# A change to a kernel

A Trainium2 kernel in raw Bass. Each change is traced through the code before it is run; then its result is given, and at the end why.

## The inputs

The reference program's inputs, by name, type and shape:

~~~text
x: float32 [4, 256, 256]
fside_BxS2xS2_0: float32 [4, 256, 256]
ctx_1024: float32 [4, 256, 128]
mask_BxS2_bf1: bool [4, 256]
L0_ffn_w1: float32 [704, 256]
L0_ffn_w2: float32 [704, 256]
L0_ffn_w3: float32 [256, 704]
L1_xattn_Wq: float32 [256, 2048]
L1_xattn_Wk: float32 [128, 1024]
L1_xattn_Wv: float32 [128, 1024]
L1_xattn_Wo: float32 [2048, 256]
L1_ffn_router_weight: float32 [8, 256]
L1_ffn_sh_gate: float32 [1024, 256]
L1_ffn_sh_up: float32 [1024, 256]
L1_ffn_sh_down: float32 [256, 1024]
L1_ffn_r_gate: float32 [128, 256]
L1_ffn_r_up: float32 [128, 256]
L1_ffn_r_down: float32 [256, 128]
~~~

## The kernel

This version passes the check below. Parts that the changes do not touch are left out, as marked.

~~~python
from contextlib import ExitStack
import concourse.bass as bass
from concourse import mybir
F32 = mybir.dt.float32
F32R = mybir.dt.float32r
BF16 = mybir.dt.bfloat16
U8 = mybir.dt.uint8
ALU = mybir.AluOpType
ACT = mybir.ActivationFunctionType
AX = mybir.AxisListType
P = 128
NB, T, D = 4, 256, 256
NT, ND = T // P, D // P
I = 128
H, DH = 16, 128
PAIRS = H // 2
BIT = 704
BIT_FULL = BIT // P
BIT_REST = BIT - BIT_FULL * P
BIT_CHUNKS = BIT_FULL + 1
INTER, ROUTED = 1024, 128
FFN = INTER + ROUTED
FFN_CHUNKS = FFN // P
# ... lines 24 to 29 left out
ATT_UNITS = 2 * PAIRS
# ... lines 31 to 46 left out
def build(nc, x_in, gu_in, guT_in, ctx_in, ctxT_in, mask_in, w12T_in, w3T_in, wqT_in, wkT_in,
          wvT_in, wo_in, routerT_in, gateT_in, upT_in, downT_in, out):
    with ExitStack() as ctx:
# ... lines 50 to 53 left out
        bank = {n: ctx.enter_context(nc.psum_tensor("bank_" + n, [P, 512], F32))
                for n in ("qa", "s0", "s1", "pt", "u", "o", "x0", "x1")}
# ... lines 56 to 58 left out
        def at_once(b):
            return FFN_CHUNKS - LATE[b]
        def ffn_chunk(b, p):
            n = at_once(b)
            return FFN_CHUNKS - 1 if p == n - 1 else p if p < n else p - 1
# ... lines 64 to 66 left out
        def ffn_lo_count(b, p):
            return (FFN_CHUNKS - 1) * b + (p + 1 if p < at_once(b) else p)
        PREP_BANKS = ("qa", "o", "s0", "s1", "qa", "o", "x1", "u", "qa", "o", "x1", "o", "s1", "pt", "x1", "o")
        def spread_place(b, s, i):
            if s == 1:
                return bank["x1"], i * P
            return (bank[("x0", "x1")[i]], 0) if b == 0 else (bank["x0"], i * D)
        def q_roots_count(b, i):
            return i + 1 if b == 0 else b + 2
        def wscale_bank(b):
            return bank["s1" if b == 0 else "x1"]
        def prep_bank(k):
            return bank[PREP_BANKS[k]]
        PREP_ORDER = (0, 2, 1, 3) + tuple(range(4, 2 * PAIRS))
        def prep_before(k):
            return max([j + 1 for j in range(k) if PREP_BANKS[j] == PREP_BANKS[k]], default=0)
        with ExitStack() as raw:
            wq_raw = sb("wq_raw", [P, H, D], F32, raw)
            wo_raw = sb("wo_raw", [P, H, D], F32, raw)
            gate_raw = sb("gate_raw", [P, ND, FFN], F32, raw)
            up_raw = sb("up_raw", [P, ND, FFN], F32, raw)
            down_raw = sb("down_raw", [P, FFN_CHUNKS, D], F32, raw)
        a_lo = sb("a_lo", [P, H, ND, P], F32R)
        c_lo = sb("c_lo", [P, H, D], F32R)
        gate_lo = sb("gate_lo", [P, ND, FFN], F32R)
        up_lo = sb("up_lo", [P, ND, FFN], F32R)
        down_lo = sb("down_lo", [P, FFN_CHUNKS, D], F32R)
        c_hi = sb("c_hi", [P, H, D], F32R)
# ... lines 95 to 97 left out
        down_hi = sb("down_hi", [P, FFN_CHUNKS, D], F32R)
        RAW, HI, LO = (gate_raw, up_raw, down_raw), (gate_hi, up_hi, down_hi), (gate_lo, up_lo, down_lo)
# ... lines 100 to 103 left out
        w3 = sb("w3", [P, BIT_CHUNKS, D], F32R)
        ident = sb("ident", [P, P])
        ones = sb("ones", [P, P])
        half_exp = sb("half_exp", [P, 2, NB, ND])
        x = sb("x", [P, NB, NT, D])
# ... lines 109 to 115 left out
        xn = sb("xn", [P, NT, D])
        xt_hi = sb("xt_hi", [P, ND, T], F32R)
        xt_lo = sb("xt_lo", [P, ND, T], F32R)
        gu = sb("gu", [P, 2, D])
        cx = sb("cx", [P, 2, I])
        cxT = sb("cxT", [P, T])
        qw = sb("qw", [P, 4, D])
        amax0 = sb("amax0", [P, 2, NB, ND])
        ratio0 = sb("ratio0", [P, 2, NB, ND])
        root0 = sb("root0", [P, 2, NB, ND])
        lnq_stats = sb("lnq_stats", [P, NB, NT, 6])
        lnq_mv = sb("lnq_mv", [P, NB, NT, 2])
        lnq_rstd = sb("lnq_rstd", [P, NB, NT])
# ... lines 129 to 135 left out
        qT = sb("qT", [P, 4, D], BF16)
        wscale = sb("wscale", [P, D])
        hs = sb("hs", [P, NT, D])
        act1 = hs[:, :, I:2 * I]
        cx_hi = sb("cx_hi", [P, 2, I], F32R)
        cx_lo = sb("cx_lo", [P, 2, I], F32R)
        cxT_hi = sb("cxT_hi", [P, T], F32R)
        cxT_lo = sb("cxT_lo", [P, T], F32R)
# ... lines 144 to 155 left out
        with ExitStack() as first:
            w3_raw = sb("w3_raw", [P, 8, D], F32, first)
            w12_raw = sb("w12_raw", [P, ND, 2 * BIT], F32, first)
            sb("unused", [P, BIT_CHUNKS, D], F32, first)
            wkT = sb("wkT", [P, PAIRS, P], F32, first)
            wvT = sb("wvT", [P, PAIRS, P], F32, first)
        qa_hi = sb("qa_hi", [P, 2, 2 * T], F32R)
        qa_lo = sb("qa_lo", [P, 2, 2 * T], F32R)
        ut_hi = sb("ut_hi", [P, T], F32R)
        prob = sb("prob", [P, 2, NT, T])
        act_raw = sb("act_raw", [P, 3, T])
        act_hi = sb("act_hi", [P, 3, T], F32R)
        act_lo = sb("act_lo", [P, 3, T], F32R)
        sig = sb("sig", [P, 3, T])
        pt_hi = sb("pt_hi", [P, 2, T], F32R)
        pt_lo = sb("pt_lo", [P, 2, T], F32R)
        yt_hi = sb("yt_hi", [P, ND, T], F32R)
        yt_lo = sb("yt_lo", [P, ND, T], F32R)
        ut_lo = sb("ut_lo", [P, T], F32R)
        S = {}
        for n in """consts x0_in x_in mask_in gu_in guT_in cx_in w12_in0 w12_in1 w3_in wk_in wv_in router_in out_done
                    abs_done gamma_mm gamma_inv bit_r12 bit_q12 bit_r3 bit_q3 w12_ready w3_ready
                    prep_mm prep_hi prep_lo ffn_w_hi ffn_w_lo router_hi router_lo
# ... lines 179 to 182 left out
                    q_prod q_wscale q_hs q_tanh q_act q_out q_x dve_self
                    bit_mm bit_sig bit_prod bit_hi bit_lo bit_y bit_x
                    ctx_hi ctx_lo mask_row
                    qa0_mm qa0_h qa0_l qa_mm qa_h qa_l s_mm s_min s_exp s_inv s_norm t_mm t_h t_l u_mm u_h u_l o_mm
                    att_x route_mm route_d route_sig route_w
                    ffn_mm ffn_sig ffn_prod ffn_hi ffn_lo ffn_lo_last ffn_y shared_x routed_x ffn_x""".split():
# ... lines 189 to 206 left out
        def _(sp):
# ... lines 208 to 240 left out
            def ternary_weights():
                for k in range(ND):
                    sp.dma_start(w12_raw[:, k, :], w12T_in[k * P:(k + 1) * P]).then_inc(S[f"w12_in{k}"], 16)
                sp.dma_start(w3_raw[:, 0:BIT_FULL, :], w3T_in[0:BIT_FULL * P].rearrange("(c p) d -> p c d", p=P)
                             ).then_inc(S["w3_in"], 16)
                sp.dma_start(w3_raw[0:BIT_REST, BIT_FULL, :], w3T_in[BIT_FULL * P:BIT]).then_inc(S["w3_in"], 16)
# ... lines 247 to 249 left out
            for b in range(1, NB):
# ... lines 251 to 256 left out
            for u in range(FFN_LOADS):
                which, half = u // 2, u % 2
                n = FFN_CHUNKS * D // 2
                src = ((gateT_in, upT_in)[which][half * P:(half + 1) * P, :] if which < 2 else
                       downT_in.rearrange("(p c) d -> p (c d)", p=P)[:, half * n:(half + 1) * n])
                sp.dma_start(ffn_part(u, RAW, 2), src).then_inc(S[f"ffn_w{u}"], 16)
            for b in range(NB - 1):
                expert_weights(b + 1)
                mask(b + 1)
                if b + 2 < NB:
# ... lines 267 to 269 left out
            store(NB - 2)
            store(NB - 1)
            sp.wait_ge(S["out_done"], 16 * NB)
        @block.tensor
        def _(pe):
            def split_mm(out_ap, w_hi, w_lo, r_hi, r_lo, start, stop):
                passes = [(w_hi, r_hi), (w_hi, r_lo), (w_lo, r_hi)]
                passes = [(w, r) for w, r in passes if w is not None and r is not None]
                for n, (w, r) in enumerate(passes):
                    last = pe.matmul(out_ap, w, r, start=start and n == 0, stop=stop and n == len(passes) - 1,
                                     skip_group_check=True)
                return last
            def turn_xn(b, kind, dst):
                for t in range(NT):
                    pe.wait_ge(S[kind + "_xn"], NT * b + t + 1)
                    for k in range(ND):
                        last = pe.transpose(dst[:, k * T + t * P:k * T + (t + 1) * P],
# ... lines 287 to 297 left out
            def q_spread(b, s):
                for i in range(2):
                    pe.wait_ge(*(S["q_root"], b + 1) if s else (S["q_roots"], q_roots_count(b, i)))
                    columns = [root0[:, i, b, k:k + 1] for k in range(ND)] if s == 0 else [sis[:, i:i + 1]]
                    dst, at = spread_place(b, s, i)
                    for j, column in enumerate(columns):
                        last = pe.matmul(dst[:, at + j * P:at + (j + 1) * P], column.to_broadcast([P, P]), ident[:, :],
                                         start=True, stop=True)
                    last.then_inc(S["q_spread"], 1)
            def q_spread_weight_scales(b, s):
                pe.wait_ge(S["q_scales"], 2 * b + s + 1)
                if b > 0 and s == 0:
                    pe.wait_ge(S["q_bf_w"], b + 1)
                if b == 0 and s == 1:
                    pe.wait_ge(S["prep_lo"], 4)
                for j in (2, 3):
                    last = pe.matmul(wscale_bank(b)[:, (j - 2) * P:(j - 1) * P],
                                     qscale[:, s, j:j + 1].to_broadcast([P, P]), ident[:, :], start=True, stop=True)
                last.then_inc(S["q_wspread"], 1)
            def q_turn_rounded(b, s):
                pe.wait_ge(S["q_rounded"], 2 * b + s + 1)
                if b == 0:
                    pe.wait_ge(S["q0_rounded_w"], s + 1)
                if s == 0:
                    for j in range(4):
                        dst = bank["x0"] if j < 2 else bank["x1"]
                        for k in range(ND):
                            last = pe.transpose(dst[:, k * 256 + (j % 2) * P:k * 256 + (j % 2 + 1) * P],
                                                qw[:, j, k * P:(k + 1) * P], ident[:, :])
                else:
                    for j in range(4):
                        last = pe.transpose(bank["x0"][:, j * P:(j + 1) * P], qw[:, j, 0:I], ident[:, :])
                last.then_inc(S["q_turned"], 1)
            def q_product(b, s):
                if b > 0:
                    q_spread_weight_scales(b, s)
                pe.wait_ge(S["q_bf"], 2 * b + s + 1)
                if s == 0:
                    pe.wait_ge(S["q_bf_w"], b + 1)
                for t in range(NT):
                    if s == 0:
                        for k in range(ND):
                            last = pe.matmul(bank["x0"][:, t * D:(t + 1) * D], qT[:, k, t * P:(t + 1) * P],
                                             qT[:, 2 + k, :], start=(k == 0), stop=(k == ND - 1))
                    else:
                        last = pe.matmul(bank["x0"][:, t * D:(t + 1) * D], qT[:, 0, t * P:(t + 1) * P],
                                         qT[:, 1, :], start=True, stop=True)
                last.then_inc(S["q_prod"], 1)
            def q_turn_act(b):
                pe.wait_ge(S["q_act"], b + 1)
                for t in range(NT):
                    last = pe.transpose(bank["x0"][:, t * P:(t + 1) * P], act1[:, t, :], ident[:, :])
                last.then_inc(S["q_xt"], 1)
            def q_piece(n, b):
                if n == 0:
                    q_spread(b, 0)
                elif n == 1:
                    q_turn_rounded(b, 0)
                elif n == 2:
                    q_product(b, 0)
                elif n == 3:
                    q_turn_act(b)
                elif n == 4:
                    q_spread(b, 1)
                elif n == 5:
                    q_turn_rounded(b, 1)
                elif n == 6:
                    q_product(b, 1)
            def bit_up(b, c):
                if c == 0:
                    pe.wait_ge(S["lnb_hi"], b + 1)
                    pe.wait_ge(S["lnb_lo"], b + 1)
                if c >= 3:
                    pe.wait_ge(S["bit_prod"], BIT_CHUNKS * b + c - 2)
                dst = bit_bank(c)
                if c < BIT_FULL:
                    sides = ((0, c * P), (T, BIT + BIT_REST + c * P))
                else:
                    sides = ((0, BIT_FULL * P),)
                first = True
                for at, col in sides:
                    for k in range(ND):
                        w = w12[:, k, col:col + P]
                        last = split_mm(dst[:, at:at + T], w, None, xt_hi[:, k, :], xt_lo[:, k, :], first, k == ND - 1)
                        first = False
                last.then_inc(S["bit_mm"], 1)
            def bit_down(b, c):
                if c == 0:
# ... lines 386 to 398 stand in the diff
                    pe.transpose(bank[free][:, 0:P], ident[:, :], ident[:, :])
            def bit_turn(b):
                turn_xn(b, "lnb", bank["x0"]).then_inc(S["lnb_t"], 1)
            def bit_layer(b, between=None, begun=0):
                for c in range(begun, BIT_CHUNKS + 2):
                    if c < BIT_CHUNKS:
                        bit_up(b, c)
                    if begun == 0 and c >= BIT_CHUNKS:
                        keep_busy(*((3, "s1"), (4, "pt"))[c - BIT_CHUNKS])
                    if c >= 2:
                        bit_down(b, c - 2)
                    if between is not None:
                        between(c)
            def att_turn(b):
                turn_xn(b, "lna", bank["x0"]).then_inc(S["lna_t"], 1)
            def queries(b, h):
                p = h // 2
                if h % 2 == 0 and p >= 1:
                    pe.wait_ge(S["qa_l"], PAIRS * b + p)
                dst = bank["qa"][:, (h % 2) * T:(h % 2 + 1) * T]
                for k in range(ND):
                    last = split_mm(dst, a_hi[:, h, k, :], a_lo[:, h, k, :], xt_hi[:, k, :], xt_lo[:, k, :],
                                    k == 0, k == ND - 1)
                if h % 2 == 1:
                    last.then_inc(S["qa_mm"], 1)
            def first_queries():
                for k in range(ND):
                    last = split_mm(bank["u"][:, 0:T], a_hi[:, 0, k, :], a_lo[:, 0, k, :], xt_hi[:, k, :],
                                    xt_lo[:, k, :], k == 0, k == ND - 1)
# ... lines 428 to 444 stand in the diff
                if h >= 1:
                    pe.wait_ge(S["t_l"], H * b + h)
                for t in range(NT):
                    for s in range(2):
                        last = pe.transpose(bank["pt"][:, s * T + t * P:s * T + (t + 1) * P],
# ... lines 450 to 468 stand in the diff
                    turn_probs(b, h)
                    if h + 4 < H:
                        queries(b, h + 4)
                    if h + 2 < H:
                        scores(b, h + 2)
                    if beside is not None:
                        beside(h, 0)
                    if h >= 1:
                        project(b, h - 1)
                    mix(b, h)
                    if beside is not None:
                        beside(h, 1)
            def ffn_turn(b):
                turn_xn(b, "lnf", bank["x0"]).then_inc(S["lnf_t"], 1)
            def route(b):
                pe.wait_ge(S["router_hi"], 1)
                pe.wait_ge(S["router_lo"], 1)
                for t in range(NT):
                    for k in range(ND):
                        cols = slice(t * P, (t + 1) * P)
                        last = split_mm(bank["x1"][:, t * NR:(t + 1) * NR], yt_hi[:, k, cols], yt_lo[:, k, cols],
                                        router_hi[:, k, :], router_lo[:, k, :], k == 0, k == ND - 1)
                last.then_inc(S["route_mm"], 1)
            def ffn_up(b, p):
                if 3 <= p < at_once(b):
                    pe.wait_ge(S["ffn_prod"], FFN_CHUNKS * b + p - 2)
                elif p >= at_once(b) + len(LATE_BANKS[b]):
                    pe.wait_ge(S["ffn_prod"], FFN_CHUNKS * b + p - len(LATE_BANKS[b]) + 1)
                elif p >= at_once(b):
                    pe.wait_ge(*(S["qa_l"], PAIRS * (b + 2)) if ffn_bank(b, p) is bank["qa"] else (S["lna_lo"], b + 2))
                dst, c = ffn_bank(b, p), ffn_chunk(b, p)
                first = True
                for at, w_hi, w_lo in ((0, gate_hi, gate_lo), (T, up_hi, up_lo)):
                    for k in range(ND):
                        cols = slice(c * P, (c + 1) * P)
                        last = split_mm(dst[:, at:at + T], w_hi[:, k, cols], w_lo[:, k, cols], yt_hi[:, k, :],
                                        yt_lo[:, k, :], first, k == ND - 1)
                        first = False
                last.then_inc(S["ffn_mm"], 1)
# ... lines 508 to 525 stand in the diff
                pe.wait_ge(S["ffn_w_lo"], FFN_UNITS)
                if not last:
                    pe.wait_ge(S["bit_prod"], BIT_CHUNKS * (b + 1) + 5)
                dst, first = ffn_bank(b, 0), True
                for y, halves in ((yt_hi, 2), (yt_lo, 1)):
                    if y is yt_lo:
                        pe.wait_ge(S["lnf_lo"], b + 1)
                    for at, weights in ((0, (gate_hi, gate_lo)), (T, (up_hi, up_lo))):
                        for k in range(ND):
                            for w in weights[:halves]:
                                last_mm = pe.matmul(dst[:, at:at + T], w[:, k, 0:P], y[:, k, :], start=first,
                                                    stop=(y is yt_lo and k == ND - 1), skip_group_check=True)
                                first = False
                last_mm.then_inc(S["ffn_mm"], 1)
            def ffn_layer(b, last):
                if not last:
                    if b > 0:
                        pe.wait_ge(S["ffn_x"], b)
                    route(b)
                n = at_once(b)
                for c in range(n + 2):
                    if not last and c == 1:
                        pe.wait_ge(S["bit_prod"], BIT_CHUNKS * (b + 2))
                    if 1 <= c < n:
                        ffn_up(b, c)
                    if last and c == ROUTE_LATE:
                        if b > 0:
                            pe.wait_ge(S["ffn_x"], b)
                        route(b)
                    if not last and c == ATT_TURN:
                        pe.wait_ge(S["bit_x"], b + 2)
                        att_turn(b + 1)
                    if c >= 2:
                        ffn_down(b, c - 2)
                    if not last and c == ATT_QUERIES:
                        pe.wait_ge(S["lna_hi"], b + 2)
                        pe.wait_ge(S["lna_lo"], b + 2)
                        queries(b + 1, 0)
                        queries(b + 1, 1)
                    if not last and c == ATT_SCORES[b]:
                        pe.wait_ge(S["ffn_prod"], FFN_CHUNKS * b + n - 2)
                        pe.wait_ge(S["ctx_lo"], b + 2)
                        scores(b + 1, 0)
                    if b + 2 < NB and c == n - 2:
                        q_turn_xn(b + 2)
                    if not last and c == ATT_SCORES[b] + 1:
                        pe.wait_ge(S["ffn_prod"], FFN_CHUNKS * b + n - 1)
                        scores(b + 1, 1)
                        queries(b + 1, 2)
                        queries(b + 1, 3)
            Q_STEPS = {(0, 1): 0, (5, 0): 1, (5, 1): 2, (8, 0): 3, (9, 1): 4, (11, 1): 5, (12, 0): 6}
            def batch(b, last):
                def beside(h, part):
                    if not last and (h, part) in Q_STEPS:
                        q_piece(Q_STEPS[h, part], b + 1)
                    if b > 0:
                        n = at_once(b - 1)
                        if (h, part) in LATE_UP[b - 1]:
                            ffn_up(b - 1, n + LATE_UP[b - 1][h, part])
                        if (h, part) in LATE_DOWN[b - 1]:
                            ffn_down(b - 1, n + LATE_DOWN[b - 1][h, part])
                    if not last and (h, part) == (14, 1):
                        bit_turn(b + 1)
                    if not last and (h, part) == (15, 1):
                        pe.wait_ge(S["s_min"], H * (b + 1))
                        bit_up(b + 1, 0)
                attention(b, beside)
                if not last:
                    pe.wait_ge(S["t_l"], H * (b + 1))
                else:
                    ffn_down(b - 1, FFN_CHUNKS - 2)
                project(b, H - 1)
                if not last:
                    bit_up(b + 1, 1)
                    if b > 0:
                        ffn_down(b - 1, FFN_CHUNKS - 1)
                    bit_up(b + 1, 2)
                    bit_down(b + 1, 0)
                    bit_layer(b + 1, lambda c: ffn_turn(b) if c == 4 else ffn_begin(b) if c == 5 else None, begun=3)
                else:
                    ffn_up(b - 1, FFN_CHUNKS - 1)
                    ffn_turn(b)
                    ffn_down(b - 1, FFN_CHUNKS - 1)
                    ffn_begin(b, last)
                ffn_layer(b, last)
            def prep_unit(k):
                if k == 3:
                    pe.wait_ge(S["q_wscale"], 1)
                u = PREP_ORDER[k]
                p = u // 2
                pe.wait_ge(S[("wq", "wo")[u % 2] + str(p * WQ_LOADS // PAIRS)], 16)
                if u < 2:
                    pe.wait_ge(S[("wk_in", "wv_in")[u]], 16)
                if prep_before(k):
                    pe.wait_ge(S["prep_lo"], prep_before(k))
                dst = prep_bank(k)
                for j in range(2):
                    raw = (wq_raw, wo_raw)[u % 2][:, 2 * p + j, :]
                    if u % 2 == 0:
                        for s in range(ND):
                            last = pe.matmul(dst[:, (j * ND + s) * P:(j * ND + s + 1) * P],
                                             raw[:, s * P:(s + 1) * P], wkT[:, p, :], start=True, stop=True)
                    else:
                        last = pe.matmul(dst[:, j * D:(j + 1) * D], wvT[:, p, :], raw, start=True, stop=True)
# ... lines 630 to 662 left out
            pe.wait_ge(S["prep_lo"], 4)
            pe.wait_ge(S["q_wscale"], 2)
            def beside_bit(c):
                if c == 1:
                    prep_unit(8)
                elif c == 5:
# ... lines 669 to 688 left out
            for b in range(NB - 1):
                batch(b, False)
            batch(NB - 1, True)
        @block.scalar
        def _(act):
            def split_hi(dst, src, done, scale=1.0):
                act.activation(dst, src, ACT.Copy, scale=scale).then_inc(done, 1)
            def ln_hi(b, kind, dst):
                act.wait_ge(S[kind + "_t"], b + 1)
                split_hi(dst[:, :, :].rearrange("p k t -> p (k t)"), bank["x0"][:, :], S[kind + "_hi"])
# ... lines 699 to 705 left out
            def q_wscale(b, s):
                act.wait_ge(S["q_wspread"], 2 * b + s + 1)
                act.copy(wscale[:, :], wscale_bank(b)[:, 0:D]).then_inc(S["q_wscale"], 1)
            def ctx_split_hi(b):
                act.wait_ge(S["cx_in"], 32 * (b + 1))
                act.copy(cx_hi[:, :, :], cx[:, :, :])
                act.copy(cxT_hi[:, :], cxT[:, :]).then_inc(S["ctx_hi"], 1)
            def queries_hi(b, p):
                act.wait_ge(S["qa_mm"], PAIRS * b + p + 1)
                split_hi(qa_hi[:, p % 2, :], bank["qa"][:, :], S["qa_h"])
            def first_queries_hi():
                act.wait_ge(S["qa0_mm"], 1)
                split_hi(qa_hi[:, 0, 0:T], bank["u"][:, 0:T], S["qa0_h"])
                act.wait_ge(S["qa_mm"], 1)
                split_hi(qa_hi[:, 0, T:2 * T], bank["qa"][:, T:2 * T], S["qa_h"])
            def exps(b, h, between=None):
                act.wait_ge(S["s_min"], H * b + h + 1)
                for t in range(NT):
# ... lines 724 to 726 left out
                    if t == 0 and between is not None:
                        between()
                last.then_inc(S["s_exp"], 1)
            def probs_hi(b, h):
                act.wait_ge(S["t_mm"], H * b + h + 1)
                split_hi(pt_hi[:, :, :].rearrange("p s t -> p (s t)"), bank["pt"][:, :], S["t_h"])
            def mix_hi(b, h):
                act.wait_ge(S["u_mm"], H * b + h + 1)
                split_hi(ut_hi[:, :], bank["u"][:, 0:T], S["u_h"])
            MIX_AMID = (11, 12, 13)
            def attention(b, last):
                for h in range(H):
# ... lines 739 to 753 left out
                    if not last:
# ... lines 755 to 758 left out
                        if h == 6:
                            q_wscale(b + 1, 0)
                        if h == 12:
                            q_wscale(b + 1, 1)
# ... lines 763 to 767 left out
            def bit_sig(b, c):
                act.wait_ge(S["bit_mm"], BIT_CHUNKS * b + c + 1)
                src = bit_bank(c)
                if c < BIT_FULL:
                    act.activation(sig[:, c % 3, :], src[:, 0:T], ACT.Tanh, scale=0.5).then_inc(S["bit_sig"], 1)
                else:
                    act.activation(sig[BIT_REST:P, c % 3, :], src[0:BIT_REST, 0:T], ACT.Tanh, scale=0.5
                                   ).then_inc(S["bit_sig"], 1)
            def bit_high(b, c):
                act.wait_ge(S["bit_prod"], BIT_CHUNKS * b + c + 1)
                rows = P if c < BIT_FULL else BIT_REST
                act.copy(act_hi[0:rows, c % 3, :], act_raw[0:rows, c % 3, :]).then_inc(S["bit_hi"], 1)
            def ffn_high(b, p):
                act.wait_ge(S["ffn_prod"], FFN_CHUNKS * b + p + 1)
                act.copy(act_hi[:, p % 3, :], act_raw[:, p % 3, :]).then_inc(S["ffn_hi"], 1)
            def ffn_sig(b, p):
                act.wait_ge(S["ffn_mm"], FFN_CHUNKS * b + p + 1)
                act.activation(sig[:, p % 3, :], ffn_bank(b, p)[:, 0:T], ACT.Tanh, scale=0.5
                               ).then_inc(S["ffn_sig"], 1)
            def batch(b, last):
                attention(b, last)
                mix_hi(b, H - 1)
                if last:
                    ffn_sig(b - 1, FFN_CHUNKS - 1)
                if b > 0:
                    ffn_high(b - 1, FFN_CHUNKS - 1)
                if not last:
                    for c in range(BIT_CHUNKS):
# ... lines 796 to 822 left out
            def prep_hi(k):
                act.wait_ge(S["prep_mm"], k + 1)
                u = PREP_ORDER[k]
                dst = (a_hi[:, 2 * (u // 2):2 * (u // 2) + 2, :, :].rearrange("p h s c -> p (h s c)") if u % 2 == 0 else
                       c_hi[:, 2 * (u // 2):2 * (u // 2) + 2, :].rearrange("p h d -> p (h d)"))
                split_hi(dst, prep_bank(k)[:, :], S["prep_hi"], scale=-SCALE if u % 2 == 0 else 1.0)
# ... lines 829 to 834 left out
            def magnitudes12(j, k):
                cols = slice(j * BIT, (j + 1) * BIT)
                magnitudes(w12[:, k, cols], w12_raw[:, k, cols], 2 * j + k)
# ... lines 838 to 843 left out
            def ternary12_done(j, k):
                act.wait_ge(S["bit_q12"], 2 * j + k + 1)
                cols = slice(j * BIT, (j + 1) * BIT)
                act.activation(w12[:, k, cols], w12_raw[:, k, cols], ACT.Copy, bias=-MAGIC
                               ).then_inc(S["w12_ready"], 1)
            def ternary3_round(part):
                w = w3_raw[:, 0:BIT_FULL, :] if part == 0 else w3_raw[0:BIT_REST, BIT_FULL, :]
                rows = P if part == 0 else BIT_REST
                act.activation(w, w, ACT.Identity, scale=inv[0:rows, 2:3], bias=magic[0:rows, 0:1]
                               ).then_inc(S["bit_r3"], 1)
            def ternary3_done(part):
                act.wait_ge(S["bit_q3"], part + 1)
                rows, cols = ((P, slice(0, BIT_FULL)), (BIT_REST, slice(BIT_FULL, BIT_CHUNKS)))[part]
                act.activation(w3[0:rows, cols, :], w3_raw[0:rows, cols, :], ACT.Copy, bias=-MAGIC
# ... lines 858 to 865 left out
            magnitudes(w3[:, 0:BIT_FULL, :], w3_raw[:, 0:BIT_FULL, :], 4)
            magnitudes(w3[0:BIT_REST, BIT_FULL, :], w3_raw[0:BIT_REST, BIT_FULL, :], 5)
            q_wscale(0, 0)
# ... lines 869 to 880 left out
            q_wscale(0, 1)
# ... lines 882 to 896 left out
            for c in range(BIT_CHUNKS):
# ... lines 898 to 920 left out
            for b in range(NB - 1):
                batch(b, False)
            batch(NB - 1, True)
        @block.gpsimd
        def _(pool):
# ... lines 926 to 945 left out
            def q_round(b, s, part):
                pool.wait_ge(S["q_scales"], 2 * b + s + 1)
                pool.nop(nofuse=True)
                w = D if s == 0 else I
# ... lines 950 to 965 left out
            def bit_low(b, c):
                pool.wait_ge(S["bit_hi"], BIT_CHUNKS * b + c + 1)
                rows = P if c < BIT_FULL else BIT_REST
                pool.tensor_tensor(act_lo[0:rows, c % 3, :], act_raw[0:rows, c % 3, :],
                                   f32(act_hi[0:rows, c % 3, :]), ALU.subtract).then_inc(S["bit_lo"], 1)
            def ffn_low(b, p):
                pool.wait_ge(S["ffn_hi"], FFN_CHUNKS * b + p + 1)
                pool.tensor_tensor(act_lo[:, p % 3, :], act_raw[:, p % 3, :], f32(act_hi[:, p % 3, :]),
# ... lines 974 to 978 left out
            def batch(b, last):
                for h in range(H):
# ... lines 981 to 995 left out
                    if b == 0 and h == 11:
                        lnq_power(2, NB)
# ... lines 998 to 1003 left out
                if b > 0 and not last:
                    ffn_low(b - 1, FFN_CHUNKS - 1)
# ... lines 1006 to 1009 left out
                if last:
                    ffn_low(b - 1, FFN_CHUNKS - 1)
                if not last:
                    for c in range(2, BIT_CHUNKS):
# ... lines 1014 to 1017 left out
                if b + 2 < NB:
# ... lines 1019 to 1036 left out
            for c in range(BIT_CHUNKS):
# ... lines 1038 to 1048 left out
            for b in range(NB - 1):
                batch(b, False)
            batch(NB - 1, True)
        @block.vector
        def _(dve):
# ... lines 1054 to 1089 left out
            def lnq_variances(batches):
# ... lines 1091 to 1095 left out
                rows = slice(batches[0], batches[-1] + 1)
                dve.tensor_scalar(lnq_rstd[:, rows, :], lnq_mv[:, rows, :, 1], LN_EPS, None, ALU.add
# ... lines 1098 to 1144 left out
            def q_scaled_w(b, s):
# ... lines 1146 to 1148 left out
                w = D if s == 0 else I
                dst, at = spread_place(b, s, 0)
                s_row = dst[:, at:at + w]
                for j in range(2):
                    dve.tensor_tensor(qw[:, 2 + j, 0:w], gu[:, j, :] if s == 0 else cx[:, j, :], s_row, ALU.mult)
            def q_scaled_x(b, s):
                w = D if s == 0 else I
                dst, at = spread_place(b, s, 1)
                inv_row = dst[:, at:at + w]
# ... lines 1158 to 1162 left out
            def q_rowmax(b, s, rows):
                w = D if s == 0 else I
                link(dve.tensor_reduce(rowmax[:, rows], qw[:, rows, 0:w], AX.X, ALU.max, apply_absolute_value=True))
# ... lines 1166 to 1168 left out
            def q_round_w0(s):
                dve.wait_ge(S["q_scales"], s + 1)
                w = D if s == 0 else I
# ... lines 1172 to 1175 left out
            def q_bf_w(b):
                dve.wait_ge(S["q_turned"], 2 * b + 1)
                dve.tensor_scalar(qT[:, 2:4, :].rearrange("p a n -> p (a n)"), bank["x1"][:, :], -MAGIC, None, ALU.add
                                  ).then_inc(S["q_bf_w"], 1)
            def q_dequant(b, s):
                dve.wait_ge(S["q_wscale"], 2 * b + s + 1)
                dve.wait_ge(S["q_prod"], 2 * b + s + 1)
                for t in range(NT):
                    last = dve.scalar_tensor_tensor(out=hs[:, t, :], in0=bank["x0"][:, t * D:(t + 1) * D],
# ... lines 1185 to 1198 left out
            def bit_act(b, c):
                n = BIT_CHUNKS * b + c + 1
                dve.wait_ge(S["bit_sig"], n)
                src, r = bit_bank(c), c % 3
                if c < BIT_FULL:
                    rows = P
                    last = dve.scalar_tensor_tensor(out=act_raw[:, r, :], in0=sig[:, r, :], scalar=1.0,
                                                    in1=src[:, T:2 * T], op0=ALU.add, op1=ALU.mult)
                else:
                    rows = BIT_REST
                    last = dve.scalar_tensor_tensor(out=act_raw[0:rows, r, :], in0=sig[rows:P, r, :], scalar=1.0,
                                                    in1=src[rows:P, 0:T], op0=ALU.add, op1=ALU.mult)
# ... lines 1211 to 1214 left out
            def bit_residual(b):
                dve.wait_ge(S["bit_y"], BIT_CHUNKS * (b + 1))
# ... lines 1217 to 1220 left out
            def ctx_split_lo(b):
                dve.wait_ge(S["ctx_hi"], b + 1)
                dve.tensor_tensor(cx_lo[:, :, :], cx[:, :, :], f32(cx_hi[:, :, :]), ALU.subtract)
                dve.tensor_tensor(cxT_lo[:, :], cxT[:, :], f32(cxT_hi[:, :]), ALU.subtract).then_inc(S["ctx_lo"], 1)
# ... lines 1225 to 1229 left out
            def queries_lo(b, p):
                dve.wait_ge(S["qa_h"], PAIRS * b + p + 1)
                dve.tensor_tensor(qa_lo[:, p % 2, :], bank["qa"][:, :], f32(qa_hi[:, p % 2, :]), ALU.subtract
                                  ).then_inc(S["qa_l"], 1)
            def first_queries_lo(head):
                dve.wait_ge(S[("qa0_h", "qa_h")[head]], 1)
                src = (bank["u"][:, 0:T], bank["qa"][:, T:2 * T])[head]
                cols = slice(head * T, (head + 1) * T)
                dve.tensor_tensor(qa_lo[:, 0, cols], src, f32(qa_hi[:, 0, cols]), ALU.subtract
                                  ).then_inc(S[("qa0_l", "qa_l")[head]], 1)
# ... lines 1240 to 1253 left out
            def probs_lo(b, h):
                dve.wait_ge(S["t_h"], H * b + h + 1)
                dve.tensor_tensor(pt_lo[:, :, :].rearrange("p s t -> p (s t)"), bank["pt"][:, :],
                                  f32(pt_hi[:, :, :].rearrange("p s t -> p (s t)")), ALU.subtract
                                  ).then_inc(S["t_l"], 1)
            def mix_lo(b, h):
                dve.wait_ge(S["u_h"], H * b + h + 1)
                dve.tensor_tensor(ut_lo[:, :], bank["u"][:, 0:T], f32(ut_hi[:, :]), ALU.subtract
# ... lines 1262 to 1277 left out
            def ffn_act(b, p):
                dve.wait_ge(S["ffn_sig"], FFN_CHUNKS * b + p + 1)
# ... lines 1280 to 1284 left out
            def route_top(b):
                dve.wait_ge(S["route_mm"], b + 1)
                hold()
                for t in range(NT):
                    last = dve.max(top8[:, t, :], bank["x1"][:, t * NR:(t + 1) * NR])
# ... lines 1290 to 1297 left out
            def shared_residual(b):
                dve.wait_ge(S["ffn_y"], FFN_CHUNKS * b + at_once(b) - 1)
                add_bank(b, "u", "shared_x")
            def routed_residual(b):
                dve.wait_ge(S["ffn_y"], FFN_CHUNKS * b + at_once(b))
                dve.wait_ge(S["shared_x"], b + 1)
                for t in range(NT):
                    last = dve.scalar_tensor_tensor(out=x[:, b, t, :], in0=bank["o"][:, t * D:(t + 1) * D],
                                                    scalar=comb[:, t:t + 1], in1=x[:, b, t, :],
                                                    op0=ALU.mult, op1=ALU.add)
                last.then_inc(S["routed_x" if LATE[b] else "ffn_x"], 1)
            def late_residual(b):
                dve.wait_ge(S["ffn_y"], FFN_CHUNKS * (b + 1))
                dve.wait_ge(S["routed_x"], b + 1)
                add_bank(b, "x1", "ffn_x")
            def batch(b, last):
                nxt = b + 1
                def beside(h):
# ... lines 1316 to 1321 left out
                    elif h == 2:
                        q_scaled_x(nxt, 0)
                        q_rowmax(nxt, 0, slice(2, 4))
                    elif h == 3:
                        q_rowmax(nxt, 0, slice(0, 2))
                        q_scales(nxt, 0)
                    elif h == 4:
                        q_ctx_amax(nxt)
                    elif h == 5:
                        q_bf_w(nxt)
                    elif h == 6:
                        q_dequant(nxt, 0).then_inc(S["q_hs"], 1)
                        q_half_product(nxt)
                    elif h == 8:
                        q_ratio1(nxt)
                    elif h == 9 and b == 0:
                        dve.wait_ge(S["x_in"], 16 * (NB - 1))
                        link(lnq_stats_of([2, 3]))
                        lnq_variances([2, 3])
                    elif h == 10:
                        q_scaled_w(nxt, 1)
                        q_scaled_x(nxt, 1)
                        q_rowmax(nxt, 1, slice(0, 4))
                        q_scales(nxt, 1)
                    elif h == 12:
                        q_dequant(nxt, 1).then_inc(S["q_out"], 1)
                    elif h == 13:
                        ln_stats_of(nxt, "lnb")
                    elif h == 14:
                        ln_apply(nxt, "lnb")
                    elif h == 15:
# ... lines 1353 to 1366 left out
                if last:
                    ffn_act(b - 1, FFN_CHUNKS - 1)
                elif b > 0:
# ... lines 1370 to 1389 left out
                for p in range(1, n):
# ... lines 1391 to 1395 left out
                    if not last:
                        if p == 1:
                            ln_lo(nxt, "lna", xt_hi, xt_lo)
                        if p == 3:
                            ctx_split_lo(nxt)
                            if b + 2 < NB:
                                lnq_apply(b + 2)
                            queries_lo(nxt, 0)
                        if p == 4:
                            mask_row(nxt)
                            if b + 2 < NB:
                                q_weight_scales(b + 2)
                        if p == 5:
                            row_minima(nxt, 0)
                            if b + 2 < NB:
# ... lines 1411 to 1415 left out
                dve.wait_ge(S["ffn_hi"], FFN_CHUNKS * b + n)
                r = (n - 1) % 3
                dve.tensor_tensor(act_lo[:, r, :], act_raw[:, r, :], f32(act_hi[:, r, :]), ALU.subtract
# ... lines 1419 to 1427 left out
            def prep_lo(k):
# ... lines 1429 to 1431 left out
                lo, hi = ((t[:, 2 * p:2 * p + 2, :, :].rearrange("p h s c -> p (h s c)") for t in (a_lo, a_hi))
                          if u % 2 == 0 else
                          (t[:, 2 * p:2 * p + 2, :].rearrange("p h d -> p (h d)") for t in (c_lo, c_hi)))
                dve.scalar_tensor_tensor(out=lo, in0=prep_bank(k)[:, :], scalar=-SCALE if u % 2 == 0 else 1.0,
                                         in1=f32(hi), op0=ALU.mult, op1=ALU.subtract).then_inc(S["prep_lo"], 1)
            def ternary_scales():
                dve.wait_ge(S["gamma_mm"], 1)
                link(dve.tensor_scalar(gam[:, :], bank["u"][:, 0:6], 1.0 / (BIT * D), None, ALU.mult))
# ... lines 1440 to 1447 left out
            def ternary3_clip(part):
                dve.wait_ge(S["bit_r3"], part + 1)
                w = w3_raw[:, 0:BIT_FULL, :] if part == 0 else w3_raw[0:BIT_REST, BIT_FULL, :]
# ... lines 1451 to 1460 left out
            q_rowmax(0, 0, slice(0, 4))
# ... lines 1462 to 1467 left out
            prep_lo(0)
            q_silu(0)
            ternary12_clip(0, 0)
            prep_lo(1)
            q_ratio1(0)
            prep_lo(2)
            ternary12_clip(0, 1)
            prep_lo(3)
            q_scaled_w(0, 1)
            q_scaled_x(0, 1)
            q_rowmax(0, 1, slice(0, 4))
# ... lines 1479 to 1486 left out
            prep_lo(4)
            ternary3_clip(0)
            ln_apply(0, "lnb")
            prep_lo(5)
# ... lines 1491 to 1494 left out
            prep_lo(6)
            lnq_variances([1])
            for c in range(BIT_CHUNKS):
                bit_act(0, c)
                if c == 0:
                    prep_lo(7)
                elif c == 1:
                    ctx_split_lo(0)
                elif c == 2:
                    prep_lo(8)
                elif c == 3:
# ... lines 1506 to 1509 left out
                elif c == 5:
                    lnq_apply(1)
            prep_lo(9)
            bit_residual(0)
            ln_stats_of(0, "lna")
            prep_lo(10)
            ln_apply(0, "lna")
            prep_lo(11)
            ln_lo(0, "lna", xt_hi, xt_lo)
            prep_lo(12)
            prep_lo(13)
# ... lines 1521 to 1528 left out
            prep_lo(14)
            prep_lo(15)
            for b in range(NB - 1):
                batch(b, False)
            batch(NB - 1, True)
def kernel(**inputs):
# ... lines 1535 to 1540 left out
    full = BIT_FULL * P
    layout = {
# ... lines 1543 to 1557 left out
        "downT": np.concatenate([t(inputs["L1_ffn_sh_down"]), t(inputs["L1_ffn_r_down"])], axis=0)
                   .reshape(FFN_CHUNKS, P, D).transpose(1, 0, 2).reshape(FFN, D),
# ... lines 1560 to 1566 left out
    args.append(nc.dram_tensor("out_x", (NB, T, D), F32, kind="ExternalOutput").ap())
    build(nc, *args)
    return run_bass_kernel_spmd(nc, [arrays], core_ids=[0]).results[0]["out_x"]
~~~

## The check

Each version is built for the chip and then run in the instruction-level simulator with its race detector on. The run must end, and the outputs must be finite and agree with the reference within bounds. A version can fail by a data race, a semaphore race, a deadlock, NaN or inf, wrong values, a read of memory that it has not written, or a refusal by the build. The simulator fills memory that was never written with NaN and refuses most reads of bytes that still belong to an earlier tile.

## Change 1, to the kernel above

~~~diff
--- before.py
+++ after.py
@@ -386,13 +386,14 @@
                     pe.wait_ge(S["w3_ready"], 2)
                     pe.wait_ge(S["prep_lo"], 8)
                 pe.wait_ge(S["bit_hi"], BIT_CHUNKS * b + c + 1)
+                rows = P if c < BIT_FULL else BIT_REST
+                for t in range(NT):
+                    pe.matmul(bank["u"][:, t * D:(t + 1) * D], act_hi[0:rows, c % 3, t * P:(t + 1) * P],
+                              w3[0:rows, c, :], start=(c == 0 and t == 0), stop=False, skip_group_check=True)
                 pe.wait_ge(S["bit_lo"], BIT_CHUNKS * b + c + 1)
-                rows = P if c < BIT_FULL else BIT_REST
-                for t in range(NT):
-                    for half in (act_hi, act_lo):
-                        last = pe.matmul(bank["u"][:, t * D:(t + 1) * D], half[0:rows, c % 3, t * P:(t + 1) * P],
-                                         w3[0:rows, c, :], start=(c == 0 and t == 0 and half is act_hi),
-                                         stop=(c == BIT_CHUNKS - 1), skip_group_check=True)
+                for t in range(NT):
+                    last = pe.matmul(bank["u"][:, t * D:(t + 1) * D], act_lo[0:rows, c % 3, t * P:(t + 1) * P],
+                                     w3[0:rows, c, :], start=False, stop=(c == BIT_CHUNKS - 1), skip_group_check=True)
                 last.then_inc(S["bit_y"], 1)
             def keep_busy(n, free):
                 for _ in range(n):
@@ -428,17 +429,26 @@
                 last.then_inc(S["qa0_mm"], 1)
             def scores(b, h):
                 if b == 0 and h == 0:
-                    pe.wait_ge(S["qa0_l"], 1)
+                    pe.wait_ge(S["qa0_h"], 1)
                 else:
-                    pe.wait_ge(S["qa_l"], PAIRS * b + h // 2 + 1)
+                    pe.wait_ge(S["qa_h"], PAIRS * b + h // 2 + 1)
                 if h >= 2:
                     pe.wait_ge(S["s_min"], H * b + h - 1)
                 dst = bank["s0"] if h % 2 == 0 else bank["s1"]
                 ring, col = (h // 2) % 2, (h % 2) * T
                 for t in range(NT):
                     cols = slice(col + t * P, col + (t + 1) * P)
-                    last = split_mm(dst[:, t * T:(t + 1) * T], qa_hi[:, ring, cols], qa_lo[:, ring, cols],
-                                    cxT_hi[:, :], cxT_lo[:, :], True, True)
+                    for half in (cxT_hi, cxT_lo):
+                        pe.matmul(dst[:, t * T:(t + 1) * T], qa_hi[:, ring, cols], half[:, :],
+                                  start=(t == 0 and half is cxT_hi), stop=False, skip_group_check=True)
+                if b == 0 and h == 0:
+                    pe.wait_ge(S["qa0_l"], 1)
+                else:
+                    pe.wait_ge(S["qa_l"], PAIRS * b + h // 2 + 1)
+                for t in range(NT):
+                    cols = slice(col + t * P, col + (t + 1) * P)
+                    last = pe.matmul(dst[:, t * T:(t + 1) * T], qa_lo[:, ring, cols], cxT_hi[:, :],
+                                     start=False, stop=True, skip_group_check=True)
                 last.then_inc(S["s_mm"], 1)
             def turn_probs(b, h):
                 pe.wait_ge(S["s_norm"], H * b + h + 1)
@@ -450,19 +460,32 @@
                                             prob[:, h % 2, t, s * P:(s + 1) * P], ident[:, :])
                 last.then_inc(S["t_mm"], 1)
             def mix(b, h):
-                pe.wait_ge(S["t_l"], H * b + h + 1)
+                pe.wait_ge(S["t_h"], H * b + h + 1)
                 if h >= 1:
                     pe.wait_ge(S["u_l"], H * b + h)
+                elif b > 0:
+                    pe.wait_ge(S["shared_x"], b)
                 for s in range(2):
-                    last = split_mm(bank["u"][:, 0:T], cx_hi[:, s, :], cx_lo[:, s, :], pt_hi[:, s, :],
-                                    pt_lo[:, s, :], s == 0, s == 1)
+                    for half in (cx_hi, cx_lo):
+                        pe.matmul(bank["u"][:, 0:T], half[:, s, :], pt_hi[:, s, :], start=(s == 0 and half is cx_hi),
+                                  stop=False, skip_group_check=True)
+                pe.wait_ge(S["t_l"], H * b + h + 1)
+                for s in range(2):
+                    last = pe.matmul(bank["u"][:, 0:T], cx_hi[:, s, :], pt_lo[:, s, :], start=False, stop=(s == 1),
+                                     skip_group_check=True)
                 last.then_inc(S["u_mm"], 1)
             def project(b, h):
+                if h == 0:
+                    pe.wait_ge(*(S["routed_x"], b) if b > 0 else (S["prep_lo"], 2 * PAIRS))
+                pe.wait_ge(S["u_h"], H * b + h + 1)
+                for t in range(NT):
+                    for half in (c_hi, c_lo):
+                        pe.matmul(bank["o"][:, t * D:(t + 1) * D], ut_hi[:, t * P:(t + 1) * P], half[:, h, :],
+                                  start=(h == 0 and t == 0 and half is c_hi), stop=False, skip_group_check=True)
                 pe.wait_ge(S["u_l"], H * b + h + 1)
                 for t in range(NT):
-                    cols = slice(t * P, (t + 1) * P)
-                    last = split_mm(bank["o"][:, t * D:(t + 1) * D], ut_hi[:, cols], ut_lo[:, cols],
-                                    c_hi[:, h, :], c_lo[:, h, :], h == 0 and t == 0, h == H - 1)
+                    last = pe.matmul(bank["o"][:, t * D:(t + 1) * D], ut_lo[:, t * P:(t + 1) * P], c_hi[:, h, :],
+                                     start=False, stop=(h == H - 1), skip_group_check=True)
                 last.then_inc(S["o_mm"], 1)
             def attention(b, beside=None):
                 for h in range(H):
@@ -508,18 +531,21 @@
             def ffn_down(b, p):
                 n, c = at_once(b), ffn_chunk(b, p)
                 pe.wait_ge(S["ffn_hi"], FFN_CHUNKS * b + p + 1)
+                if p == n and b + 2 < NB:
+                    pe.wait_ge(S["q_wscale"], 2 * (b + 3))
+                dst = bank["u"] if p < n - 1 else bank["o"] if p == n - 1 else bank["x1"]
+                for t in range(NT):
+                    for half in (down_hi, down_lo):
+                        pe.matmul(dst[:, t * D:(t + 1) * D], act_hi[:, p % 3, t * P:(t + 1) * P], half[:, c, :],
+                                  start=(t == 0 and half is down_hi and p in (0, n - 1, n)), stop=False,
+                                  skip_group_check=True)
                 if p == n - 1:
                     pe.wait_ge(S["ffn_lo_last"], b + 1)
                 else:
                     pe.wait_ge(S["ffn_lo"], ffn_lo_count(b, p))
-                if p == n and b + 2 < NB:
-                    pe.wait_ge(S["q_wscale"], 2 * (b + 3))
-                dst = bank["u"] if p < n - 1 else bank["o"] if p == n - 1 else bank["x1"]
-                for t in range(NT):
-                    cols = slice(t * P, (t + 1) * P)
-                    last = split_mm(dst[:, t * D:(t + 1) * D], act_hi[:, p % 3, cols], act_lo[:, p % 3, cols],
-                                    down_hi[:, c, :], down_lo[:, c, :], t == 0 and p in (0, n - 1, n),
-                                    p in (n - 2, n - 1, FFN_CHUNKS - 1))
+                for t in range(NT):
+                    last = pe.matmul(dst[:, t * D:(t + 1) * D], act_lo[:, p % 3, t * P:(t + 1) * P], down_hi[:, c, :],
+                                     start=False, stop=p in (n - 2, n - 1, FFN_CHUNKS - 1), skip_group_check=True)
                 last.then_inc(S["ffn_y"], 1)
             def ffn_begin(b, last=False):
                 pe.wait_ge(S["lnf_hi"], b + 1)
~~~

### Trace

1. Hunks in order.
- `bit_down`: the `act_hi` products into bank u move before the `bit_lo` wait; the `act_lo` products follow.
- `scores`: the `qa_hi` products need only `qa0_h`/`qa_h`; the `qa_lo` product follows `qa0_l`/`qa_l`. Banks s0/s1 now get one start per bank.
- `mix`: the `pt_hi` products follow `t_h`, `pt_lo` follows `t_l`; a `shared_x` wait is added at h=0, b>0. Bank u.
- `project`: the `ut_hi` products follow `u_h`, `ut_lo` follows `u_l`; waits on `routed_x` or `prep_lo` are added at h=0. Bank o.
- `ffn_down`: the `act_hi` products precede the lo wait; the `q_wscale` wait moves ahead of them. Banks u, o, x1.

2. `bit_down`, flags. At c=0 the order is hi t0 (start), hi t1, lo t0, lo t1. The start clears the written bits of the whole bank u, so hi t1 finds clear bits in columns 256:512 and overwrites, and both lo products add. At c=3 nothing starts. At c=5, `rows` = 704-640 = 64, with `act_hi[0:64]`, `w3[0:64]` and 128 output partitions; all add. This agrees with the Trainium skill's PSUM page on one start per bank with disjoint columns.

3. `bit_down`, bank u at c=0. Does the early write overtake a reader? For b=0 the line `pe.wait_ge(S["prep_lo"], 8)` stands before it. Bank u is prep bank 7, and `prep_lo(7)` on DVE gives count 8. For b+1, `bit_down(b + 1, 0)` comes after `project(b, H - 1)`, which waits `u_l` >= 16(b+1), the last DVE read of u. The removed position of `bit_lo` protected only `act_lo`, written by GpSimd, which has no PSUM access. The ring also holds: `act_hi` slot c%3 is rewritten after `bit_prod(c)`, hence after `bit_mm(c)`, and PE issues `bit_up(c)` after `bit_down(c-3)`; matmuls complete in program order.

4. `scores`, flags. t0/cxT_hi starts and clears the bank, t0/cxT_lo adds, t1/cxT_hi overwrites clear bits in 256:512, t1/cxT_lo adds, then both `qa_lo` products add. These are the three old products per half. A second start at t=1 is absent, so t0's bits survive for its late `qa_lo` add, as needed.

5. `scores`, operands. Is `qa_hi` ready? For b=0, h=0, `qa0_h` >= 1 covers columns 0:256; for h=1, `qa_h` >= 1 covers 256:512. For h=14, `qa_h` >= 8b+8 covers pair 7. Is `cxT_lo` ready without the DVE wait? For b>0 `ffn_layer` waits `ctx_lo` >= b+2 before `scores(b+1, 0)`. For b=0, DVE runs `ctx_split_lo(0)` at bit chunk 1, before `ln_lo(0, "lna", ...)`. `first_queries` multiplies `xt_lo` and so follows that; the printed lines do not show its wait, but that read is unchanged by the diff. `qa0_h` follows `qa0_mm`, so `cxT_lo` is complete.

6. `scores`, banks. For h=2 the wait is `s_min` >= 1 plus the preceding `turn_probs(b, 0)`, which waits `s_norm` >= 1; head 0's exps are past by then. Same for h=15: head 13 was normalised. For b>0, h=0 and 1 have `ffn_prod` waits of n-2 and n-1 beyond 9(b-1). The delicate one is b=0, h=1: s1 is prep bank 12, read by `prep_lo(12)` on DVE, and ACT's `qa_h` does not order that. The end of `scores(0, 0)` still waits `qa0_l` >= 1 on PE. DVE's `first_queries_lo` calls are not printed; the visible order has `prep_lo(12)` and `prep_lo(13)` just before the omitted lines 1521 to 1528, where they most plausibly stand. That closes s1 if the calls are there. For s0 at h=0, prep bank 3 and the bit chunks are DVE reads before `ln_lo`.

7. `mix`. s=0 cx_hi starts; the other three hi products and both `pt_lo` products add: six as before. `pt_hi` comes from `t_h` >= 16b+h+1. It is rewritten after `t_mm(h+1)`, and PE issues that transpose after `mix(h)`. Bank u at h=0, b=0: ACT and DVE read `first_queries` data there, and PE has passed `qa0_l` in `scores(0, 0)`. At h=0, b=1: `shared_x` >= 1 means `shared_residual(0)` finished reading u. At h=7: `u_l` >= 16b+7. `cx_lo` is made before `cxT_lo`'s increment, both covered in step 5.

8. Can the new `shared_x` wait hang? `shared_residual(b-1)` needs `ffn_y` 9(b-1)+n-1, produced by PE in `ffn_layer(b-1)` before this mix. Its call line is hidden, but the old `mix(b, 0)` overwrote u after `t_l`, so the passing version needed that DVE read before `probs_lo(b, 0)`. Nothing in it waits for this mix. No cycle appears.

9. `project`. At h=0, t0/c_hi starts; t1/c_hi overwrites clear bits; the rest add through h=15. Bank o at b=0: `prep_lo` >= 16, since prep 15 uses o; DVE issues `prep_lo(15)` before `batch(0)`. At b>0: is `routed_x` really incremented? `routed_residual` chooses `"routed_x" if LATE[b] else "ffn_x"`. LATE's definition is not printed, but batch b unconditionally runs `ffn_down(b - 1, FFN_CHUNKS - 1)` after `ffn_layer(b-1)`, so p = 8 is late for b-1 = 0, 1, 2 and LATE is nonzero there. Counts reach 1, 2, 3 as waited. Its `ffn_y` 9(b-1)+n comes from PE's `ffn_layer`, already issued, so the wait is reachable; the old write after `u_l(b, 0)` likewise needed it before `mix_lo(b, 0)`.

10. `ut_hi` lifetime: `mix_hi(h)` waits `u_mm(h)`, and PE runs `project(h-1)` before `mix(h)`, so the hi reads are finished.

11. `ffn_down`. Starts for p = 0, n-1, n are still on the first t0 hi product; other products keep their operands. For p=0 in u, the reader to fear is `bit_residual(b+1)`. Ordering it came through `ffn_prod`→`ffn_hi`, which was and is waited first; the GpSimd lo step reads no PSUM. The DVE order around `ffn_act(b, 0)` is not printed. For p=n-1 in o, the attention residual reads o before `lnf`, hence before `ffn_turn(b)`. For p=n in x1, the wait `q_wscale` >= 2(b+3) precedes the write: b=0 gives 6, batch 2's second copy. For b=2 there is no such q work, and `route_top` is a DVE read whose order against `ffn_act` is not printed. `act_raw` reuse remains guarded, since `ffn_lo` is still waited before the function ends and before the next `ffn_up`.

12. Legality: every product keeps F32R operands, M = 128, N = 256, one bank. No buffer grows.

13. Weighing. No certain fault emerges. The early writes that lost a DVE wait got `shared_x`, `routed_x` or `prep_lo`, or have an earlier PE wait. The riskiest access is `scores(0, 1)` into s1, closed by `pe.wait_ge(S["qa0_l"], 1)` inside the preceding `scores(0, 0)`, with hidden DVE placement as the residual doubt. The forecast is a pass.

Verdict before the run: it passes the check (chance of passing: 86 in 100).

### Result

The version passed the check. It also gave the right result on a Trainium2 chip.

## Why change 1 passed

A near version failed with a data race:

~~~text
PsumBankConflict: PSUM bank conflict (core 0): PE WRITE(bank_u) and the earlier DVE READ(bank_u) both use PSUM bank 4, partitions 0-31, and nothing orders them: the earlier instruction is DVE instruction #352 and engine PE is only synchronized with DVE instructions through #351.
Prior Instruction I-6323 : DVE TensorTensor wait:S[ffn_y]>=6 out=[dt.float32@x_set:[[2048, 128], [1, 512]]] in=[dt.float32@bank_u_set:[[512, 128], [1, 512]], dt.float32@x_set:[[2048, 128], [1, 512]]] op=AluOpType.add  update:S[shared_x]++1
[cut]
~~~

From that version to this one:

~~~diff
--- before.py
+++ after.py
@@ -464,4 +464,6 @@
                 if h >= 1:
                     pe.wait_ge(S["u_l"], H * b + h)
+                elif b > 0:
+                    pe.wait_ge(S["shared_x"], b)
                 for s in range(2):
                     for half in (cx_hi, cx_lo):
@@ -474,4 +476,6 @@
                 last.then_inc(S["u_mm"], 1)
             def project(b, h):
+                if h == 0:
+                    pe.wait_ge(*(S["routed_x"], b) if b > 0 else (S["prep_lo"], 2 * PAIRS))
                 pe.wait_ge(S["u_h"], H * b + h + 1)
                 for t in range(NT):
~~~

`mix` now starts bank u after `t_h`, an ACT increment. Before the change, `pe.wait_ge(S["t_l"], H * b + h + 1)` came first. That is a DVE increment, and at h = 0 of a later batch it also placed the write behind the earlier DVE read of u in `shared_residual`. The added `pe.wait_ge(S["shared_x"], b)` restores this order.

The near version lacks that wait, and its message names a DVE add reading bank_u, waiting `S[ffn_y]>=6` and updating `S[shared_x]++1`. That is `shared_residual(0)`, since 9·0 + `at_once(0)` − 1 = 6 with `at_once(0)` = 7. The PE write is likely the first `pt_hi` product of `mix(1, 0)`. PE was synchronized with DVE through #351, one short of the reader, #352.

The deciding rule is in the Trainium skill's PSUM page: two engines on one bank and quadrant must be ordered, reads included. The message applies it to bank 4, partitions 0-31.

At b = 0 the branch is not needed: PE has already passed `qa0_l`. At h ≥ 1 `u_l` covers the last read. The wait cannot close a cycle, because the `ffn_y` increments it depends on come from products issued in `ffn_layer(b-1)`, ahead of this mix. The started bank keeps one start, so the moved lo products still add.

The trace in hindsight. The forecast was right. Steps 7 and 8 decided it: they tie `shared_x` to the read of u, and infer that the old `t_l` wait carried that order. The near version's message confirms the read is unordered without the wait.

Step 6 is false in "For s0 at h=0, prep bank 3": counted from 0, as the trace does for 7, 12 and 15, `PREP_BANKS[2]` is s0 and entry 3 is s1.

Steps 5, 6, 9 and 11 rested on left-out lines: the wait before `first_queries`, the place of the `first_queries_lo` calls, LATE, and the DVE order around `ffn_act(b, 0)` and `route_top`. The pass settles these for the simulator's race detector. The trace named no second fault.

To carry over. When a matmul that starts a PSUM bank moves from a wait on one engine's increment to an earlier wait on another's, list the first engine's previous reads of that bank, across the batch boundary too, and find the wait that now orders each.
